# A change to a kernel

A Trainium2 kernel in raw Bass. Each change is traced through the code before it is run; then its result is given, and at the end why.

## The inputs

The reference program's inputs, by name, type and shape:

~~~text
L0_attn_x: float32 [32, 256, 128]
L0_attn_Wq: float32 [128, 128]
L0_attn_bq: float32 [128]
L0_attn_Wk: float32 [128, 128]
L0_attn_bk: float32 [128]
L0_attn_Wv: float32 [128, 128]
L0_attn_bv: float32 [128]
L0_attn_Wo: float32 [128, 128]
L0_attn_bo: float32 [128]
L0_ffn_w_router: float32 [128, 8]
L0_ffn_w1: float32 [8, 128, 256]
L0_ffn_w3: float32 [8, 128, 256]
L0_ffn_w2: float32 [8, 256, 128]
L0_ffn_sw1: float32 [128, 256]
L0_ffn_sw3: float32 [128, 256]
L0_ffn_sw2: float32 [256, 128]
~~~

## The kernel

This version passes the check below. Parts that the changes do not touch are left out, as marked.

~~~python
from contextlib import ExitStack
import concourse.bass as bass
from concourse import mybir
F32 = mybir.dt.float32
F32R = mybir.dt.float32r
BF16 = mybir.dt.bfloat16
U32 = mybir.dt.uint32
ALU = mybir.AluOpType
ACT = mybir.ActivationFunctionType
AX = mybir.AxisListType
P = 128
BANK = 512
NJ = 4
ROWS = P // NJ
EPS = 1e-5
MASKED = -3.0e38
def program(nc, x, wq, bq, wk, bk, wv, bv, wo, bo, w_router, w1, w3, w2, sw1, sw3, sw2, out):
    B, S, D = x.shape
    E, _, HID = w1.shape
    HD = 8
    H = D // HD
    NG = H // NJ
    SEQS = 2
    T = SEQS * S
    NT = T // P
    QT = S // P
    GROUPS = B // SEQS
    NE = E + 1
    NH = HID // P
    STEPS = NE * NH
    PAIRS = NG * SEQS * NJ // 2
    UNITS = SEQS * 3
    SLOTS = 4
    SCALE = float(HD) ** -0.5
    ONE = 3 * HD
    assert D == P and T == BANK and QT == 2 and NH == 2 and GROUPS % 2 == 0 and E == 8
    x_v = x.rearrange("(g s) (t p) d -> g p (s t) d", s=SEQS, p=P)
    out_v = out.rearrange("(g s) (t p) d -> g p (s t) d", s=SEQS, p=P)
    with ExitStack() as ctx:
        def sb(name, shape, dt=F32):
# ... lines 41 to 47 stand in the diff
        wraw = sb("wraw", [P, 4, P])
        wqk = sb("wqk", [P, 2, P])
        wqkhi, wqklo = sb("wqkhi", [P, 2, P], F32R), sb("wqklo", [P, 2, P], F32R)
        wvr = sb("wvr", [P, P + E])
        woT = sb("woT", [P, P])
        bqk = sb("bqk", [P, 2])
        bv_b, bo_b = sb("bv_b", [P, P]), sb("bo_b", [P, P])
        ident, identb = sb("ident", [P, P]), sb("identb", [P, P], BF16)
        causal = sb("causal", [P, 4, P], BF16)
        onerow = sb("onerow", [P, 1])
        iota8 = sb("iota8", [P, E])
        minushalf = sb("minushalf", [P, NT])
        xin = [sb(f"xin{i}", [P, NT, D]) for i in range(2)]
# ... lines 61 to 64 left out
        xT = [sb(f"xT{i}", [P, T]) for i in range(2)]
        xThi = [sb(f"xThi{i}", [P, T], F32R) for i in range(2)]
        xTlo = [sb(f"xTlo{i}", [P, T], F32R) for i in range(2)]
        qkhi = [sb(f"qkhi{i}", [P, T], F32R) for i in range(2)]
        qklo = [sb(f"qklo{i}", [P, T], F32R) for i in range(2)]
        qst = sb("qst", [P, NG, T], F32R)
        qm = sb("qm", [P, NG, T], F32R)
        kbd = sb("kbd", [P, NG, NJ, T], F32R)
        va = [sb(f"va{i}", [P, NT, H, ROWS]) for i in range(2)]
        mx = sb("mx", [P, NG, NT, NJ])
        mcol = sb("mcol", [P, 2, NT, P])
        pt = sb("pt", [P, SLOTS, 2, 3 * P])
        oT = sb("oT", [P, NG, T])
        rec, on = sb("rec", [P, NT, H]), sb("on", [P, NT, D])
# ... lines 79 to 82 left out
        gate1, gate2 = sb("gate1", [P, NT]), sb("gate2", [P, NT])
        hot1, hot2 = sb("hot1", [P, NT, E]), sb("hot2", [P, NT, E])
        cw1, cw2, cw = sb("cw1", [P, NT, E]), sb("cw2", [P, NT, E]), sb("cw", [P, NT, E])
        act1 = [sb(f"act1_{i}", [P, T]) for i in range(2)]
# ... lines 87 to 97 stand in the diff
        waited = sem("waited")
        x_in = [sem(f"x_in{i}") for i in range(2)]
        stored = [sem(f"stored{i}") for i in range(2)]
# ... lines 101 to 107 left out
        xT_copied = sem("xT_copied")
        xT_hi = sem("xT_hi")
        xT_split = sem("xT_split")
        qk_full = sem("qk_full")
        qk_hi = sem("qk_hi")
        qk_split = sem("qk_split")
        qk_stacked = sem("qk_stacked")
# ... lines 115 to 119 left out
        qk_scores = sem("qk_scores")
        max_done = sem("max_done")
# ... lines 122 to 124 left out
        kq_scores = sem("kq_scores")
        exp_done = sem("exp_done")
# ... lines 127 to 129 left out
        oN_full = sem("oN_full")
# ... lines 131 to 134 left out
        h1_full = sem("h1_full")
        h3_full = sem("h3_full")
        silu_done = sem("silu_done")
        hid_done = sem("hid_done")
        y_full = sem("y_full")
        y_added = sem("y_added")
# ... lines 141 to 154 stand in the diff
            return M[USES.index(use) % 2]
        def freed(use, n, group):
            at = USES.index(use)
            before = [k for k in range(at % 2, at, 2) if (group if USES[k] in FINISH else n) is not None]
            if before:
                kind, k = USES[before[-1]]
                base = n if (kind, k) not in FINISH else group
            elif group is None:
                return None
            else:
                kind, k = USES[len(USES) - 2 + at % 2]
                base = group
# ... lines 167 to 169 left out
        def bank_free(pe, use, n, group):
            wait = freed(use, n, group)
            if wait:
                pe.wait_ge(*wait)
# ... lines 174 to 180 left out
        def x_count(n, par):
            return None if n is None else 8 * n + (8 if par else 16)
        block = ctx.enter_context(nc.Block())
        @block.sync
# ... lines 185 to 194 stand in the diff
                    sp.dma_start(bqk[ROWS * j:ROWS * j + ROWS, n:n + 1],
                                 b[ROWS * j:ROWS * j + ROWS].rearrange("(g d) -> d g", d=HD),
# ... lines 197 to 226 stand in the diff
                    sp.dma_start(xin[par][:], x_v[bass.ds(n + 1, 1)].rearrange("o p t d -> (o p) t d"))\
                      .then_inc(x_in[par], 16)
                sp.wait_ge(y_added, 1 + YADDS * (group + 1))
                sp.dma_start(out_v[bass.ds(group, 1)].rearrange("o p t d -> (o p) t d"), res[par][:])\
                  .then_inc(stored[par], 16)
            over_groups(sp, step)
            for s in stored:
# ... lines 234 to 255 stand in the diff
                                        bo_b[:].unsqueeze(1).broadcast_to([P, NT, D]), ALU.add).then_inc(xres_done, 1)
# ... lines 257 to 266 stand in the diff
                diag = pt[:, p % SLOTS, :, 0:2 * P]
                nc.gpsimd.affine_select(out=diag, in_=diag, compare_op=ALU.is_ge, fill=0.0, base=0,
                                        pattern=[[0, 2], [0, 2], [1, P]], channel_multiplier=-1).then_inc(p_masked, 1)
            def step(n, group, par):
# ... lines 271 to 292 stand in the diff
            def hi_of_qk(n):
                for o in range(2):
                    act.wait_ge(qk_full, 2 * n + o + 1)
                    if o == 0 and not (isinstance(n, int) and n == 0):
                        act.wait_ge(qk_stacked, STACKS * n)
                    nc.scalar.activation(qkhi[o][:], bank(("qk", o))[:], ACT.Identity,
# ... lines 299 to 329 stand in the diff
                act.wait_ge(o_full, NG * group + g + 1)
                nc.scalar.activation(oT[:, g, :], Y[g % 2][:], ACT.Copy).then_inc(o_copied, 1)
            over_groups(act, step)
        @block.vector
# ... lines 334 to 361 stand in the diff
                    nc.vector.bn_stats(stats[:, t, :], xin[par][:, t, :]).then_inc(stats_done, 1)
                dve.wait_ge(stats_done, NT * (n + 1))
                dve.sem_inc(waited)
# ... lines 365 to 367 left out
                nc.vector.tensor_scalar(vareps[:], mv[:, :, 1], EPS, None, ALU.add).then_inc(var_done, 1)
            def norm_apply(n, par):
                dve.wait_ge(rstd_done, n + 1)
                for t in range(NT):
                    nc.vector.tensor_scalar(xn[:, t, :], xin[par][:, t, :], mv[:, t, 0:1], rstd[:, t:t + 1],
                                            ALU.subtract, ALU.mult).then_inc(xn_done, 1)
# ... lines 374 to 379 stand in the diff
                                               in1=qkhi[o][:].bitcast(F32), op0=ALU.add, op1=ALU.subtract)\
                  .then_inc(qk_split, 1)
            def copy_v(n, par, k):
                dve.wait_ge(vr_full, 2 * n + k + 1)
                src = bank(("vr", k))[:, 0:2 * (P + E)].rearrange("p (t c) -> p t c", t=2)
                for t in range(2):
                    last = nc.vector.tensor_tensor(va[par][:, 2 * k + t, :, 0:HD],
                                                   src[:, t, 0:P].rearrange("p (h d) -> p h d", d=HD),
                                                   bv_b[:].rearrange("p (h d) -> p h d", d=HD), ALU.add)
                last.then_inc(v_copied, 1)
                nc.vector.tensor_copy(lg[par][:, 2 * k:2 * k + 2, :], src[:, :, P:P + E]).then_inc(lg_copied, 1)
            def route_top(group, par):
                dve.wait_ge(lg_copied, 2 * (group + 1))
                dve.sem_inc(waited)
# ... lines 394 to 402 left out
            def route_gates(group):
# ... lines 404 to 410 left out
                nc.vector.tensor_scalar(gden[:], expgap[:], 1.0, None, ALU.add).then_inc(routed, 1)
# ... lines 412 to 414 left out
                nc.vector.tensor_tensor(cw1[:], hot1[:], gate1[:].unsqueeze(2).broadcast_to([P, NT, E]),
                                        ALU.mult)
                nc.vector.tensor_tensor(gate2[:], expgap[:], gate1[:], ALU.mult).then_inc(routed, 1)
                dve.wait_ge(routed, k + 5)
                nc.vector.tensor_tensor(cw2[:], hot2[:], gate2[:].unsqueeze(2).broadcast_to([P, NT, E]),
# ... lines 420 to 435 stand in the diff
                                        ALU.mult).then_inc(m_split, 1)
                dve.wait_ge(m_split, 2 * (NG * n + g) + 1)
                nc.vector.scalar_tensor_tensor(out=cols[:, :, :, ONE + 1].bitcast(F32R), in0=mx[:, g], scalar=-1.0,
                                               in1=cols[:, :, :, ONE], op0=ALU.mult,
                                               op1=ALU.subtract).then_inc(m_split, 1)
            def add_max(n, g):
# ... lines 442 to 447 stand in the diff
                r = rec[:, t, :].rearrange("p (g j) -> p g j", j=NJ)
                nc.vector.reciprocal(r, src[:, :, :, HD]).then_inc(rec_done, 1)
                dve.wait_ge(rec_done, NT * group + t + 1)
                nc.vector.tensor_tensor(on[:, t, :].rearrange("p (j g d) -> p g j d", g=NG, d=HD), src[:, :, :, 0:HD],
                                        r.unsqueeze(3).broadcast_to([P, NG, NJ, HD]), ALU.mult).then_inc(on_done, 1)
            def hidden(group, s):
                dve.wait_ge(h3_full, STEPS * group + s + 1)
                dve.wait_ge(silu_done, STEPS * group + s + 1)
                nc.vector.tensor_tensor(hid[s // NH % 2][:, s % NH, :], act1[s % 2][:], A[s % 2][:, 1, :],
                                        ALU.mult).then_inc(hid_done, 1)
            def add_expert(group, par, e):
                dve.wait_ge(y_full, NE * group + e + 1)
                if e == 0:
                    dve.wait_ge(xres_done, group + 1)
                if e < E:
                    for t in range(NT):
# ... lines 464 to 466 left out
                        nc.vector.scalar_tensor_tensor(out=acc[:, t, :], in0=Y[e % 2][:, t * D:(t + 1) * D],
                                                       scalar=cw[:, t, e:e + 1], in1=before[:, t, :],
                                                       op0=ALU.mult, op1=ALU.add).then_inc(y_added, 1)
                else:
                    dve.wait_ge(y_added, 1 + YADDS * group + NT * E)
                    dve.wait_ge(stored[par], 16 + 8 * group - (8 if par else 0))
                    nc.vector.tensor_tensor(res[par][:], acc[:], Y[e % 2][:].rearrange("p (t d) -> p t d", d=D),
# ... lines 474 to 524 stand in the diff
            last.then_inc(wT_ready, 1)
            def three(o, hi, lo, xhi, xlo):
                nc.tensor.matmul(o, hi, xhi, start=True, stop=False)
                nc.tensor.matmul(o, hi, xlo, start=False, stop=False)
                return nc.tensor.matmul(o, lo, xhi, start=False, stop=True)
            def transpose_x(n, group):
                bank_free(pe, ("xT", 0), n, group)
                pe.wait_ge(xn_done, NT * (n + 1))
                for t in range(NT):
                    last = nc.tensor.transpose(bank(("xT", 0))[:, t * P:(t + 1) * P], xn[:, t, :], ident[:])
                last.then_inc(xT_full, 1)
            def project_qk(n, group, par):
                pe.wait_ge(xT_split, n + 1)
                for o in range(2):
                    bank_free(pe, ("qk", o), n, group)
# ... lines 540 to 545 stand in the diff
                        last = nc.tensor.matmul(bank(("vr", k))[:, t * (P + E):(t + 1) * (P + E)],
# ... lines 547 to 579 stand in the diff
            def pair_scores(group, p):
                g, b, j0 = of_pair(p)
                if p == 0:
                    pe.wait_ge(hid_done, 1 + STEPS * group)
                if p % 4 == 0:
                    pe.wait_ge(qm_done, NG * group + g + 1)
                if p >= 2:
                    pe.wait_ge(exp_done, PAIRS * group + p - 1)
                for a in range(2):
                    o = A[p % 2][:, a, 0:3 * P].rearrange("p (c q) -> p c q", q=P)
                    for kt, columns in ((1, o[:, 0:2]), (0, o[:, 0:3:2])):
                        last = nc.tensor.matmul(columns, kbd[:, g, j0 + a, b * S + kt * P:b * S + (kt + 1) * P],
                                                qm[:, g, b * S:(b + 1) * S].rearrange("p (c q) -> p c q", q=P),
                                                start=True, stop=True)
                last.then_inc(kq_scores, 1)
            def pair_output(group, par, p):
# ... lines 596 to 599 left out
                if p % 4 == 0 and g >= 2:
                    pe.wait_ge(o_copied, NG * group + g - 1)
                pe.wait_ge(p_masked, PAIRS * group + p + 1)
                for a in range(2):
                    j = j0 + a
                    o = Y[g % 2][ROWS * j:ROWS * (j + 1), b * S:(b + 1) * S]
                    h = NG * j + g
                    pr = pt[:, p % SLOTS, a, :].rearrange("p (c q) -> p c q", q=P)
                    nc.tensor.matmul(o.rearrange("p (c q) -> p c q", q=P), va[par][:, QT * b, h, :], pr[:, 0:3:2],
                                     start=True, stop=False)
                    last = nc.tensor.matmul(o[:, P:2 * P], va[par][:, QT * b + 1, h, :], pr[:, 1],
# ... lines 611 to 628 stand in the diff
                else:
                    pe.wait_ge(y_added, 1 + YADDS * group + NT * (e - 1))
                pe.wait_ge(hid_done, 1 + STEPS * group + NH * (e + 1))
                if e == NE - 1:
                    pe.wait_ge(onT_copied, group + 1)
                for t in range(NT):
                    o, c = Y[e % 2][:, t * D:(t + 1) * D], slice(t * P, (t + 1) * P)
                    for hh in range(NH):
                        last = nc.tensor.matmul(o, hid[e % 2][:, hh, c], w2s[:, e, hh, :], start=(hh == 0),
                                                stop=(hh == NH - 1 and e < NE - 1))
# ... lines 639 to 652 stand in the diff
                for t in range(NT):
                    last = nc.tensor.transpose(bank(("onT", 0))[:, t * P:(t + 1) * P], on[:, t, :], ident[:])
                last.then_inc(onT_full, 1)
# ... lines 656 to 701 stand in the diff
        "L0_attn_bo", "L0_ffn_w_router", "L0_ffn_w1", "L0_ffn_w3", "L0_ffn_w2", "L0_ffn_sw1", "L0_ffn_sw3",
        "L0_ffn_sw2"]
def kernel(**inputs):
# ... lines 705 to 718 left out
~~~

## The check

Each version is built for the chip and then run in the instruction-level simulator with its race detector on. The run must end, and the outputs must be finite and agree with the reference within bounds. A version can fail by a data race, a semaphore race, a deadlock, NaN or inf, wrong values, a read of memory that it has not written, or a refusal by the build. The simulator fills memory that was never written with NaN and refuses most reads of bytes that still belong to an earlier tile.

## Change 1, to the kernel above

~~~diff
--- before.py
+++ after.py
@@ -41,7 +41,6 @@
             return ctx.enter_context(nc.sbuf_tensor(name, shape, dt))
         def sem(name):
             return ctx.enter_context(nc.semaphore(name))
-        w13 = sb("w13", [P, NE, HID])
         w1hi, w1lo = sb("w1hi", [P, NE, HID], F32R), sb("w1lo", [P, NE, HID], F32R)
         w3hi, w3lo = sb("w3hi", [P, NE, HID], F32R), sb("w3lo", [P, NE, HID], F32R)
         w2s = sb("w2s", [P, NE, NH, D])
@@ -87,11 +86,14 @@
         hid = [sb(f"hid{i}", [P, NH, T]) for i in range(2)]
         acc = sb("acc", [P, NT, D])
         res = [sb(f"res{i}", [P, NT, D]) for i in range(2)]
+        w1raw = pt[:].rearrange("p s a c -> p (s a c)")[:, 0:NE * HID].rearrange("p (e h) -> p e h", h=HID)
+        w3raw = w2s[:].rearrange("p e a d -> p e (a d)")
         A = [ctx.enter_context(nc.psum_tensor(f"A{i}", [P, 2, BANK], F32)) for i in range(2)]
         Y = [ctx.enter_context(nc.psum_tensor(f"Y{i}", [P, BANK], F32)) for i in range(2)]
         M = [ctx.enter_context(nc.psum_tensor(f"M{i}", [P, BANK], F32)) for i in range(2)]
-        d_watt, d_wexp, d_w2, d_bias = sem("d_watt"), sem("d_wexp"), sem("d_w2"), sem("d_bias")
-        c_pool, c_dve, c_ones = sem("c_pool"), sem("c_dve"), sem("c_ones")
+        d_watt, d_w1, d_w3, d_w2, d_bias = sem("d_watt"), sem("d_w1"), sem("d_w3"), sem("d_w2"), sem("d_bias")
+        c_ident, c_small, c_kzero = sem("c_ident"), sem("c_small"), sem("c_kzero")
+        c_va, c_zero, c_onerow, c_ones = sem("c_va"), sem("c_zero"), sem("c_onerow"), sem("c_ones")
         wT_ready, wT_copied = sem("wT_ready"), sem("wT_copied")
         wqk_hi, wqk_split = sem("wqk_hi"), sem("wqk_split")
         wexp_hi, wexp_split = sem("wexp_hi"), sem("wexp_split")
@@ -141,14 +143,18 @@
         STACKS = 16 * 2 * NJ * 3
         ROUTE = 2 * NT + 9
         YADDS = E * NT + 1
-        FIRST = 3
-        USES = [("xT", 0), ("qk", 0), ("qk", 1), ("vr", 0), ("vr", 1)]
+        PER_SLOT = 2
+        X_AT, V_AT, QK_AT = 2, 4, 7
+        FIRST = 4
+        SLOTS_G = UNITS // PER_SLOT
+        USES = [("xT", 0), ("vr", 0), ("vr", 1), ("qk", 0), ("qk", 1)]
         USES += [("oN", t) for t in range(NT)] + [("onT", 0)]
         FINISH = set(USES[5:])
-        for g in range(NG + 1):
+        for slot in range(NG * SLOTS_G + 1):
+            g, k = divmod(slot, SLOTS_G)
             if g < NG:
-                USES += [("scores", UNITS * g + k) for k in range(UNITS)]
-            if g > 0:
+                USES += [("scores", PER_SLOT * slot + u) for u in range(PER_SLOT)]
+            if g > 0 and k == 0:
                 USES += [("mT", g - 1)]
         assert len(USES) % 2 == 0
         def bank(use):
@@ -185,10 +191,9 @@
         def _(sp):
             for s in stored:
                 sp.sem_inc(s, 16)
+            sp.dma_start(xin[0][:], x_v[0]).then_inc(x_in[0], 16)
             for n, w in enumerate((wq, wk, wv, wo)):
                 sp.dma_start(wraw[:, n, :], w).then_inc(d_watt, 16)
-            sp.dma_start(xin[0][:], x_v[0]).then_inc(x_in[0], 16)
-            sp.dma_start(xin[1][:], x_v[1]).then_inc(x_in[1], 16)
             sp.dma_start(wvr[:, P:P + E], w_router).then_inc(d_watt, 16)
             for n, b in enumerate((bq, bk)):
                 for j in range(NJ):
@@ -197,30 +202,41 @@
                                  allow_slow_non_contiguous=True).then_inc(d_bias, 16)
             for b, t in ((bv, bv_b), (bo, bo_b)):
                 sp.dma_start(t[:], b.partition_broadcast(P)).then_inc(d_bias, 16)
-            sp.dma_start(w13[:, 0:E, :], w1.rearrange("e d h -> d e h")).then_inc(d_wexp, 16)
-            sp.dma_start(w13[:, E, :], sw1).then_inc(d_wexp, 16)
-            for e in range(E):
-                sp.dma_start(w2s[:, e], w2[e].rearrange("(a p) d -> p a d", p=P)).then_inc(d_w2, 16)
-            sp.dma_start(w2s[:, E], sw2.rearrange("(a p) d -> p a d", p=P)).then_inc(d_w2, 16)
-            def stack(n):
-                for o, (dst, parts) in enumerate(((qst, (qkhi, qkhi, qklo)), (kbd, (qkhi, qklo, qkhi)))):
-                    sp.wait_ge(qk_split, 2 * n + o + 1)
-                    for j in range(NJ):
-                        for r in range(3):
-                            at = ROWS * j + HD * r
-                            to = dst[at:at + HD] if o == 0 else dst[at:at + HD, :, j, :]
-                            sp.dma_start(to.bitcast(F32), parts[r][o][ROWS * j:ROWS * j + ROWS, :].bitcast(F32)).then_inc(qk_stacked, 16)
+            for raw, w, sw, there in ((w1raw, w1, sw1, d_w1), (w3raw, w3, sw3, d_w3)):
+                sp.dma_start(raw[:, 0:E, :], w.rearrange("e d h -> d e h")).then_inc(there, 16)
+                sp.dma_start(raw[:, E, :], sw).then_inc(there, 16)
+            sp.dma_start(xin[1][:], x_v[1]).then_inc(x_in[1], 16)
+            def stack(o, dst, parts):
+                for j in range(NJ):
+                    for r in range(3):
+                        at = ROWS * j + HD * r
+                        to = dst[at:at + HD] if o == 0 else dst[at:at + HD, :, j, :]
+                        sp.dma_start(to.bitcast(F32), parts[r][o][ROWS * j:ROWS * j + ROWS, :].bitcast(F32))\
+                          .then_inc(qk_stacked, 16)
+            def stack_q(n):
+                sp.wait_ge(qk_split, 2 * n + 1)
+                stack(0, qst, (qkhi, qkhi, qklo))
+            def stack_k(n, group):
+                sp.wait_ge(qk_split, 2 * n + 2)
+                sp.sem_inc(waited)
+                if group is None:
+                    sp.wait_ge(c_ones, NJ)
+                else:
+                    sp.wait_ge(kq_scores, PAIRS * (group + 1))
+                stack(1, kbd, (qkhi, qklo, qkhi))
             def step(n, group, par):
                 if group is None:
-                    sp.wait_ge(c_ones, NJ)
-                    stack(n)
-                    sp.wait_ge(wexp_split, 1)
-                    sp.dma_start(w13[:, 0:E, :], w3.rearrange("e d h -> d e h")).then_inc(d_wexp, 16)
-                    sp.dma_start(w13[:, E, :], sw3).then_inc(d_wexp, 16)
+                    sp.wait_ge(c_zero, 1)
+                    stack_q(n)
+                    stack_k(n, group)
+                    sp.wait_ge(wexp_split, 2)
+                    for e in range(E):
+                        sp.dma_start(w2s[:, e], w2[e].rearrange("(a p) d -> p a d", p=P)).then_inc(d_w2, 16)
+                    sp.dma_start(w2s[:, E], sw2.rearrange("(a p) d -> p a d", p=P)).then_inc(d_w2, 16)
                     return
                 if n is not None:
-                    sp.wait_ge(kq_scores, PAIRS * (group + 1))
-                    stack(n)
+                    stack_q(n)
+                    stack_k(n, group)
                 if n is not None and not (isinstance(n, int) and n == GROUPS - 1):
                     sp.wait_ge(xn_done, NT * (group + 1))
                     sp.wait_ge(xres_done, group + 1)
@@ -234,22 +250,20 @@
                 sp.wait_ge(s, 16 + 16 * GROUPS // 2)
         @block.gpsimd
         def _(pool):
-            nc.gpsimd.memset(ident[:], 0.0).then_inc(c_pool, 1)
-            nc.gpsimd.memset(identb[:], 0.0).then_inc(c_pool, 1)
-            nc.gpsimd.memset(causal[:], 0.0).then_inc(c_pool, 1)
-            pool.wait_ge(c_pool, 3)
-            for m in (ident, identb):
-                nc.gpsimd.affine_select(out=m[:], in_=m[:], compare_op=ALU.not_equal, fill=1.0, base=0,
-                                        pattern=[[-1, P]], channel_multiplier=1).then_inc(c_pool, 1)
+            nc.gpsimd.memset(ident[:], 0.0).then_inc(c_ident, 1)
+            nc.gpsimd.memset(identb[:], 0.0).then_inc(c_small, 1)
+            nc.gpsimd.memset(causal[:], 0.0).then_inc(c_small, 1)
+            pool.wait_ge(c_ident, 1)
+            nc.gpsimd.affine_select(out=ident[:], in_=ident[:], compare_op=ALU.not_equal, fill=1.0, base=0,
+                                    pattern=[[-1, P]], channel_multiplier=1).then_inc(c_ident, 1)
+            nc.gpsimd.memset(minushalf[:], -0.5).then_inc(c_small, 1)
+            pool.wait_ge(c_small, 3)
+            nc.gpsimd.affine_select(out=identb[:], in_=identb[:], compare_op=ALU.not_equal, fill=1.0, base=0,
+                                    pattern=[[-1, P]], channel_multiplier=1).then_inc(c_small, 1)
             nc.gpsimd.affine_select(out=causal[:], in_=causal[:], compare_op=ALU.is_ge, fill=MASKED, base=0,
-                                    pattern=[[0, 4], [-1, P]], channel_multiplier=1).then_inc(c_pool, 1)
+                                    pattern=[[0, 4], [-1, P]], channel_multiplier=1).then_inc(c_small, 1)
             nc.gpsimd.iota(iota8[:], pattern=[[1, E]], base=0, channel_multiplier=0,
-                           allow_small_or_imprecise_dtypes=True).then_inc(c_pool, 1)
-            nc.gpsimd.memset(minushalf[:], -0.5).then_inc(c_pool, 1)
-            nc.gpsimd.memset(qst[:].bitcast(F32), 0.0).then_inc(c_pool, 1)
-            nc.gpsimd.memset(kbd[:].bitcast(F32), 0.0).then_inc(c_pool, 1)
-            nc.gpsimd.memset(mcol[:], 0.0).then_inc(c_pool, 1)
-            pool.wait_ge(d_bias, 16 * (2 * NJ + 2))
+                           allow_small_or_imprecise_dtypes=True).then_inc(c_small, 1)
             def xres_of(n, par, count):
                 pool.wait_ge(x_in[par], count)
                 nc.gpsimd.tensor_tensor(xres[par][:], xin[par][:],
@@ -257,10 +271,6 @@
             def inverse_deviation(n):
                 pool.wait_ge(var_done, n + 1)
                 nc.gpsimd.tensor_tensor(rstd[:], vareps[:], minushalf[:], ALU.pow).then_inc(rstd_done, 1)
-            def split_x(n, par):
-                pool.wait_ge(xT_hi, n + 1)
-                nc.gpsimd.tensor_tensor(xTlo[par][:], xT[par][:], xThi[par][:].bitcast(F32),
-                                        ALU.subtract).then_inc(xT_split, 1)
             def mask(group, p):
                 pool.wait_ge(exp_done, PAIRS * group + p + 1)
                 pool.sem_inc(waited)
@@ -271,22 +281,19 @@
                 count = x_count(n, 1 - par)
                 if group is None:
                     inverse_deviation(n)
+                    nc.gpsimd.memset(kbd[:].bitcast(F32), 0.0).then_inc(c_kzero, 1)
+                    pool.wait_ge(d_bias, 16 * (2 * NJ + 2))
                     xres_of(n, 1 - par, count)
-                    split_x(n, 1 - par)
                     return
                 for p in range(PAIRS):
                     if p == 0 and n is not None:
                         inverse_deviation(n)
                     mask(group, p)
-                    if p == 5 and n is not None:
-                        xres_of(n, 1 - par, count)
-                    if p == 6 and n is not None:
-                        split_x(n, 1 - par)
+                if n is not None:
+                    xres_of(n, 1 - par, count)
             over_groups(pool, step)
         @block.scalar
         def _(act):
-            act.wait_ge(wT_copied, 2)
-            nc.scalar.activation(wqkhi[:], wqk[:], ACT.Copy).then_inc(wqk_hi, 1)
             def split_x(n, par):
                 act.wait_ge(xT_copied, n + 1)
                 nc.scalar.activation(xThi[par][:], bank(("xT", 0))[:], ACT.Copy).then_inc(xT_hi, 1)
@@ -299,31 +306,34 @@
                                          bias=bqk[:, o:o + 1]).then_inc(qk_hi, 1)
             def step(n, group, par):
                 if group is None:
+                    act.wait_ge(wT_copied, 2)
+                    nc.scalar.activation(wqkhi[:], wqk[:], ACT.Copy).then_inc(wqk_hi, 1)
+                    split_x(n, 1 - par)
                     act.wait_ge(d_bias, 16 * (2 * NJ + 2))
-                    split_x(n, 1 - par)
                     hi_of_qk(n)
-                    for k, hi in enumerate((w1hi, w3hi)):
-                        act.wait_ge(d_wexp, 32 * (k + 1))
-                        nc.scalar.activation(hi[:], w13[:], ACT.Copy).then_inc(wexp_hi, 1)
+                    for hi, raw, there in ((w1hi, w1raw, d_w1), (w3hi, w3raw, d_w3)):
+                        act.wait_ge(there, 32)
+                        nc.scalar.activation(hi[:], raw, ACT.Copy).then_inc(wexp_hi, 1)
                     return
                 for p in range(PAIRS):
                     act.wait_ge(kq_scores, PAIRS * group + p + 1)
                     nc.scalar.activation(pt[:, p % SLOTS], A[p % 2][:, :, 0:3 * P], ACT.Exp, scale=SCALE)\
                       .then_inc(exp_done, 1)
-                    if p == 2:
+                    if p == 1:
                         act.wait_ge(routed, ROUTE * group + 2 * NT + 2)
                         nc.scalar.activation(expgap[:], gap[:], ACT.Exp).then_inc(gap_exp, 1)
-                    if p == 5 and n is not None:
+                    if p == X_AT and n is not None:
                         split_x(n, 1 - par)
-                    if p == 9 and n is not None:
+                    if p == QK_AT + 1 and n is not None:
                         hi_of_qk(n)
                     if p % 4 == 2 and p > 4:
                         copy_o(act, group, p // 4 - 1)
-                copy_o(act, group, NG - 1)
                 for s in range(STEPS):
                     act.wait_ge(h1_full, STEPS * group + s + 1)
                     nc.scalar.activation(act1[s % 2][:], A[s % 2][:, 0, :], ACT.Silu).then_inc(silu_done, 1)
-                    if s == 3:
+                    if s == 0:
+                        copy_o(act, group, NG - 1)
+                    if s == 2:
                         act.wait_ge(onT_full, group + 1)
                         nc.scalar.activation(onT[:], bank(("onT", 0))[:], ACT.Copy).then_inc(onT_copied, 1)
             def copy_o(act, group, g):
@@ -334,28 +344,32 @@
         def _(dve):
             dve.sem_inc(hid_done)
             dve.sem_inc(y_added)
-            for i in range(2):
-                nc.vector.memset(va[i][:], 0.0).then_inc(c_dve, 1)
-            dve.wait_ge(c_dve, 2)
-            for i in range(2):
-                nc.vector.memset(va[i][:, :, :, HD:HD + 1], 1.0).then_inc(c_dve, 1)
-            dve.wait_ge(c_pool, 11)
-            nc.vector.tensor_reduce(onerow[:], ident[:].rearrange("p (j r) -> p j r", r=ROWS)[:, :, ONE:ONE + 2],
-                                    AX.XY, ALU.add).then_inc(c_dve, 1)
-            dve.wait_ge(wT_ready, 1)
-            for o in range(2):
-                nc.vector.tensor_copy(wqk[:, o, :].rearrange("p (j d g) -> p j g d", j=NJ, d=HD),
-                                      A[0][:, 0, o * P:(o + 1) * P].rearrange("p (j g d) -> p j g d", j=NJ, d=HD))\
-                  .then_inc(wT_copied, 1)
-            nc.vector.tensor_copy(wvr[:, 0:P], A[0][:, 0, 2 * P:3 * P]).then_inc(wT_copied, 1)
-            nc.vector.tensor_copy(woT[:], A[0][:, 0, 3 * P:4 * P]).then_inc(wT_copied, 1)
-            dve.wait_ge(wqk_hi, 1)
-            nc.vector.tensor_tensor(wqklo[:], wqk[:], wqkhi[:].bitcast(F32), ALU.subtract).then_inc(wqk_split, 1)
-            dve.wait_ge(c_dve, 5)
-            for j in range(NJ):
-                rows = slice(ROWS * j, ROWS * (j + 1))
-                nc.vector.tensor_scalar(kbd[rows, :, j, :], kbd[rows, :, j, :].bitcast(F32), onerow[rows, 0:1], None,
-                                        ALU.add).then_inc(c_ones, 1)
+            def attention_weights():
+                dve.wait_ge(wT_ready, 1)
+                for o in range(2):
+                    nc.vector.tensor_copy(wqk[:, o, :].rearrange("p (j d g) -> p j g d", j=NJ, d=HD),
+                                          A[0][:, 0, o * P:(o + 1) * P].rearrange("p (j g d) -> p j g d", j=NJ, d=HD))\
+                      .then_inc(wT_copied, 1)
+                nc.vector.tensor_copy(wvr[:, 0:P], A[0][:, 0, 2 * P:3 * P]).then_inc(wT_copied, 1)
+                nc.vector.tensor_copy(woT[:], A[0][:, 0, 3 * P:4 * P]).then_inc(wT_copied, 1)
+                dve.wait_ge(wqk_hi, 1)
+                nc.vector.tensor_tensor(wqklo[:], wqk[:], wqkhi[:].bitcast(F32), ALU.subtract).then_inc(wqk_split, 1)
+            def value_padding():
+                for i in range(2):
+                    nc.vector.memset(va[i][:], 0.0).then_inc(c_va, 1)
+                dve.wait_ge(c_va, 2)
+                for i in range(2):
+                    nc.vector.memset(va[i][:, :, :, HD:HD + 1], 1.0).then_inc(c_va, 1)
+            def ones_of_k():
+                dve.wait_ge(c_ident, 2)
+                nc.vector.tensor_reduce(onerow[:], ident[:].rearrange("p (j r) -> p j r", r=ROWS)[:, :, ONE:ONE + 2],
+                                        AX.XY, ALU.add).then_inc(c_onerow, 1)
+                dve.wait_ge(c_onerow, 1)
+                dve.wait_ge(c_kzero, 1)
+                for j in range(NJ):
+                    rows = slice(ROWS * j, ROWS * (j + 1))
+                    nc.vector.tensor_scalar(kbd[rows, :, j, :], kbd[rows, :, j, :].bitcast(F32), onerow[rows, 0:1],
+                                            None, ALU.add).then_inc(c_ones, 1)
             def norm_stats(n, par, count):
                 dve.wait_ge(x_in[par], count)
                 for t in range(NT):
@@ -374,6 +388,10 @@
             def copy_x(n, par):
                 dve.wait_ge(xT_full, n + 1)
                 nc.vector.tensor_copy(xT[par][:], bank(("xT", 0))[:]).then_inc(xT_copied, 1)
+            def lo_of_x(n, par):
+                dve.wait_ge(xT_hi, n + 1)
+                nc.vector.tensor_tensor(xTlo[par][:], xT[par][:], xThi[par][:].bitcast(F32),
+                                        ALU.subtract).then_inc(xT_split, 1)
             def lo_of_qk(n, o):
                 dve.wait_ge(qk_hi, 2 * n + o + 1)
                 nc.vector.scalar_tensor_tensor(out=qklo[o][:], in0=bank(("qk", o))[:], scalar=bqk[:, o:o + 1],
@@ -420,16 +438,17 @@
                                         ALU.mult).then_inc(routed, 1)
                 dve.wait_ge(routed, k + 6)
                 nc.vector.tensor_tensor(cw[:], cw1[:], cw2[:], ALU.add).then_inc(routed, 1)
-            def maxima(n, g):
-                for k in range(UNITS):
-                    b, u = divmod(k, 3)
-                    src = bank(("scores", UNITS * g + k))
-                    dve.wait_ge(qk_scores, UNITS * (NG * n + g) + k + 1)
-                    if u == 0:
-                        o, i = mx[:, g, QT * b, :], src[:].rearrange("p (j k) -> p j k", j=NJ)
-                    else:
-                        o, i = mx[:, g, QT * b + 1, 2 * u - 2:2 * u], src[:].rearrange("p (j k) -> p j k", j=2)
-                    nc.vector.reduce_max(o, i, AX.X).then_inc(max_done, 1)
+            def row_maxima(n, k):
+                b, u = divmod(k % UNITS, 3)
+                g = k // UNITS
+                src = bank(("scores", k))
+                dve.wait_ge(qk_scores, UNITS * NG * n + k + 1)
+                if u == 0:
+                    o, i = mx[:, g, QT * b, :], src[:].rearrange("p (j k) -> p j k", j=NJ)
+                else:
+                    o, i = mx[:, g, QT * b + 1, 2 * u - 2:2 * u], src[:].rearrange("p (j k) -> p j k", j=2)
+                nc.vector.reduce_max(o, i, AX.X).then_inc(max_done, 1)
+            def split_max(n, g):
                 cols = mcol[:, g % 2].rearrange("p t (j r) -> p t j r", r=ROWS)
                 dve.wait_ge(max_done, UNITS * (NG * n + g + 1))
                 nc.vector.tensor_scalar(cols[:, :, :, ONE].bitcast(F32R), mx[:, g], -1.0, None,
@@ -442,6 +461,15 @@
                 dve.wait_ge(mT_full, NG * n + g + 1)
                 nc.vector.tensor_tensor(qm[:, g, :], qst[:, g, :].bitcast(F32), bank(("mT", g))[:],
                                         ALU.add).then_inc(qm_done, 1)
+            def maxima(n, slot):
+                g, k = divmod(slot, SLOTS_G)
+                if g < NG:
+                    for u in range(PER_SLOT):
+                        row_maxima(n, PER_SLOT * slot + u)
+                    if k == SLOTS_G - 1:
+                        split_max(n, g)
+                if g > 0 and k == 0:
+                    add_max(n, g - 1)
             def normalise(group, t):
                 src = bank(("oN", t))[:].rearrange("p (g j r) -> p g j r", g=NG, r=ROWS)
                 dve.wait_ge(oN_full, NT * group + t + 1)
@@ -474,51 +502,54 @@
                                             ALU.add).then_inc(y_added, 1)
             def step(n, group, par):
                 count = x_count(n, 1 - par)
+                if group is None:
+                    value_padding()
                 if n is not None:
                     norm_stats(n, 1 - par, count)
-                if group is not None:
+                if group is None:
+                    for z in (qst[:].bitcast(F32), mcol[:]):
+                        nc.vector.memset(z, 0.0).then_inc(c_zero, 1)
+                else:
                     route_top(group, par)
                 if n is not None:
                     norm_apply(n, 1 - par)
-                if group is not None:
+                if group is None:
+                    attention_weights()
+                else:
                     route_gates(group)
                 if n is not None:
+                    copy_x(n, 1 - par)
+                    lo_of_x(n, 1 - par)
                     if group is None:
                         dve.wait_ge(d_bias, 16 * (2 * NJ + 2))
-                    copy_x(n, 1 - par)
+                    copy_v(n, 1 - par, 0)
+                    copy_v(n, 1 - par, 1)
                     lo_of_qk(n, 0)
                     lo_of_qk(n, 1)
-                    copy_v(n, 1 - par, 0)
-                    copy_v(n, 1 - par, 1)
-                if group is None:
-                    for g in range(NG):
-                        maxima(n, g)
-                        if g > 0:
-                            add_max(n, g - 1)
-                    add_max(n, NG - 1)
-                    for k, (hi, lo) in enumerate(((w1hi, w1lo), (w3hi, w3lo))):
+                if group is None:
+                    ones_of_k()
+                    for k, (lo, raw, hi) in enumerate(((w1lo, w1raw, w1hi), (w3lo, w3raw, w3hi))):
                         dve.wait_ge(wexp_hi, k + 1)
-                        nc.vector.tensor_tensor(lo[:], w13[:], hi[:].bitcast(F32), ALU.subtract).then_inc(wexp_split, 1)
+                        nc.vector.tensor_tensor(lo[:], raw, hi[:].bitcast(F32), ALU.subtract).then_inc(wexp_split, 1)
+                    for slot in range(NG * SLOTS_G + 1):
+                        maxima(n, slot)
                     return
                 for e in range(NE):
-                    hidden(group, NH * e)
-                    hidden(group, NH * e + 1)
+                    for hh in range(NH):
+                        s = NH * e + hh
+                        hidden(group, s)
+                        if e == 0:
+                            for t in range(hh * NT // NH, (hh + 1) * NT // NH):
+                                normalise(group, t)
+                        if n is not None and 0 <= s - FIRST <= NG * SLOTS_G:
+                            maxima(n, s - FIRST)
                     if e > 0:
                         add_expert(group, par, e - 1)
-                    if e == 0:
-                        for t in range(NT):
-                            normalise(group, t)
-                    if n is not None and FIRST <= e <= FIRST + NG:
-                        g = e - FIRST
-                        if g < NG:
-                            maxima(n, g)
-                        if g > 0:
-                            add_max(n, g - 1)
                 add_expert(group, par, NE - 1)
             over_groups(dve, step)
         @block.tensor
         def _(pe):
-            pe.wait_ge(c_pool, 11)
+            pe.wait_ge(c_ident, 2)
             pe.wait_ge(d_watt, 16 * 5)
             for k in range(4):
                 last = nc.tensor.transpose(A[0][:, 0, k * P:(k + 1) * P], wraw[:, k, :], ident[:])
@@ -540,6 +571,7 @@
                     three(bank(("qk", o))[:], wqkhi[:, o, :], wqklo[:, o, :], xThi[par][:], xTlo[par][:])\
                         .then_inc(qk_full, 1)
             def project_v(n, group, par):
+                pe.wait_ge(xT_copied, n + 1)
                 for k in range(2):
                     bank_free(pe, ("vr", k), n, group)
                     for t in range(2):
@@ -547,33 +579,39 @@
                                                 xT[par][:, (2 * k + t) * P:(2 * k + t + 1) * P], wvr[:],
                                                 start=True, stop=True)
                     last.then_inc(vr_full, 1)
-            def scores(n, group, g):
-                if g == 0:
+            def scores(n, group, k):
+                g = k // UNITS
+                b, u = divmod(k % UNITS, 3)
+                if k == 0:
                     pe.wait_ge(qk_stacked, STACKS * (n + 1))
-                for k in range(UNITS):
-                    b, u = divmod(k, 3)
-                    use = ("scores", UNITS * g + k)
-                    o = bank(use)
-                    bank_free(pe, use, n, group)
-                    at = b * S + (P if u else 0)
-                    q = qst[:, g, at:at + P]
-                    if u == 0:
-                        nc.tensor.matmul(o[:].rearrange("p (j k) -> p j k", j=NJ), q, kbd[:, g, :, at:at + P],
-                                         start=True, stop=False)
-                        last = nc.tensor.matmul(o[:].rearrange("p (j k) -> p j k", j=NJ), identb[:], causal[:],
-                                                start=False, stop=True)
-                    else:
-                        nc.tensor.matmul(o[:].rearrange("p (j k) -> p j k", j=2), q,
-                                         kbd[:, g, 2 * u - 2:2 * u, b * S:(b + 1) * S], start=True, stop=False)
-                        last = nc.tensor.matmul(o[:].rearrange("p (j k) -> p j k", j=2)[:, :, P:2 * P], identb[:],
-                                                causal[:, 0:2, :], start=False, stop=True)
-                    last.then_inc(qk_scores, 1)
+                o = bank(("scores", k))
+                bank_free(pe, ("scores", k), n, group)
+                at = b * S + (P if u else 0)
+                q = qst[:, g, at:at + P]
+                if u == 0:
+                    nc.tensor.matmul(o[:].rearrange("p (j k) -> p j k", j=NJ), q, kbd[:, g, :, at:at + P],
+                                     start=True, stop=False)
+                    last = nc.tensor.matmul(o[:].rearrange("p (j k) -> p j k", j=NJ), identb[:], causal[:],
+                                            start=False, stop=True)
+                else:
+                    nc.tensor.matmul(o[:].rearrange("p (j k) -> p j k", j=2), q,
+                                     kbd[:, g, 2 * u - 2:2 * u, b * S:(b + 1) * S], start=True, stop=False)
+                    last = nc.tensor.matmul(o[:].rearrange("p (j k) -> p j k", j=2)[:, :, P:2 * P], identb[:],
+                                            causal[:, 0:2, :], start=False, stop=True)
+                last.then_inc(qk_scores, 1)
             def transpose_max(n, group, g):
                 bank_free(pe, ("mT", g), n, group)
                 pe.wait_ge(m_split, 2 * (NG * n + g + 1))
                 for t in range(NT):
                     last = nc.tensor.transpose(bank(("mT", g))[:, t * P:(t + 1) * P], mcol[:, g % 2, t, :], ident[:])
                 last.then_inc(mT_full, 1)
+            def prepare_maxima(n, group, slot):
+                g, k = divmod(slot, SLOTS_G)
+                if g < NG:
+                    for u in range(PER_SLOT):
+                        scores(n, group, PER_SLOT * slot + u)
+                if g > 0 and k == 0:
+                    transpose_max(n, group, g - 1)
             def of_pair(p):
                 g, r = divmod(p, SEQS * 2)
                 return g, r // 2, (r % 2) * 2
@@ -611,18 +649,17 @@
                                             start=False, stop=True)
                 if p % 4 == 3:
                     last.then_inc(o_full, 1)
-            def up(group, par, e):
-                for hh in range(NH):
-                    s = NH * e + hh
-                    if s < 2:
-                        pe.wait_ge(exp_done, PAIRS * (group + 1) - 1 + s)
-                    else:
-                        pe.wait_ge(hid_done, STEPS * group + s)
-                    c = slice(hh * P, (hh + 1) * P)
-                    three(A[s % 2][:, 0, :], w1hi[:, e, c], w1lo[:, e, c], xThi[par][:], xTlo[par][:])\
-                        .then_inc(h1_full, 1)
-                    three(A[s % 2][:, 1, :], w3hi[:, e, c], w3lo[:, e, c], xThi[par][:], xTlo[par][:])\
-                        .then_inc(h3_full, 1)
+            def up(group, par, s):
+                e, hh = divmod(s, NH)
+                if s < 2:
+                    pe.wait_ge(exp_done, PAIRS * (group + 1) - 1 + s)
+                else:
+                    pe.wait_ge(hid_done, STEPS * group + s)
+                c = slice(hh * P, (hh + 1) * P)
+                three(A[s % 2][:, 0, :], w1hi[:, e, c], w1lo[:, e, c], xThi[par][:], xTlo[par][:])\
+                    .then_inc(h1_full, 1)
+                three(A[s % 2][:, 1, :], w3hi[:, e, c], w3lo[:, e, c], xThi[par][:], xTlo[par][:])\
+                    .then_inc(h3_full, 1)
             def down(group, e):
                 if e < 2:
                     pe.wait_ge(o_copied, NG * (group + 1) - 1 + e)
@@ -639,14 +676,14 @@
                     if e == NE - 1:
                         last = nc.tensor.matmul(o, onT[:, c], woT[:], start=False, stop=True)
                 last.then_inc(y_full, 1)
-            def attention_rows(n, group):
-                for t in range(NT):
-                    bank_free(pe, ("oN", t), n, group)
+            def attention_rows(n, group, t):
+                bank_free(pe, ("oN", t), n, group)
+                if t == 0:
                     pe.wait_ge(o_copied, NG * (group + 1))
-                    for g in range(NG):
-                        last = nc.tensor.transpose(bank(("oN", t))[:, g * P:(g + 1) * P], oT[:, g, t * P:(t + 1) * P],
-                                                   ident[:])
-                    last.then_inc(oN_full, 1)
+                for g in range(NG):
+                    last = nc.tensor.transpose(bank(("oN", t))[:, g * P:(g + 1) * P], oT[:, g, t * P:(t + 1) * P],
+                                               ident[:])
+                last.then_inc(oN_full, 1)
             def attention_columns(n, group):
                 bank_free(pe, ("onT", 0), n, group)
                 pe.wait_ge(on_done, NT * (group + 1))
@@ -656,46 +693,48 @@
             def step(n, group, par):
                 if group is None:
                     transpose_x(n, group)
+                    pe.wait_ge(wT_copied, 4)
+                    project_v(n, group, 1 - par)
                     pe.wait_ge(wqk_split, 1)
                     project_qk(n, group, 1 - par)
-                    pe.wait_ge(wT_copied, 4)
-                    project_v(n, group, 1 - par)
-                    for g in range(NG):
-                        scores(n, group, g)
-                        if g > 0:
-                            transpose_max(n, group, g - 1)
-                    transpose_max(n, group, NG - 1)
+                    pe.wait_ge(c_small, 6)
+                    for slot in range(NG * SLOTS_G + 1):
+                        if slot == SLOTS_G:
+                            pe.wait_ge(c_zero, 2)
+                        prepare_maxima(n, group, slot)
                     pe.wait_ge(wexp_split, 2)
                     pe.wait_ge(d_w2, 16 * NE)
-                    pe.wait_ge(c_dve, 4)
+                    pe.wait_ge(c_va, 4)
                     return
                 lag = 3
                 for p in range(PAIRS + lag):
                     if p < PAIRS:
                         pair_scores(group, p)
                     if n is not None:
-                        if p == 4:
+                        if p == X_AT:
                             transpose_x(n, group)
-                        if p == 8:
+                        if p == V_AT:
+                            project_v(n, group, 1 - par)
+                        if p == QK_AT:
                             project_qk(n, group, 1 - par)
-                        if p == 10:
-                            project_v(n, group, 1 - par)
+                    if p == PAIRS + lag - 2:
+                        up(group, par, 0)
                     if p >= lag:
                         pair_output(group, par, p - lag)
                 for e in range(NE):
-                    up(group, par, e)
+                    for hh in range(NH):
+                        s = NH * e + hh
+                        if s > 0:
+                            up(group, par, s)
+                        if e == 0:
+                            for t in range(hh * NT // NH, (hh + 1) * NT // NH):
+                                attention_rows(n, group, t)
+                        if s == 2:
+                            attention_columns(n, group)
+                        if n is not None and 0 <= s - FIRST <= NG * SLOTS_G:
+                            prepare_maxima(n, group, s - FIRST)
                     if e > 0:
                         down(group, e - 1)
-                    if e == 0:
-                        attention_rows(n, group)
-                    if e == 1:
-                        attention_columns(n, group)
-                    if n is not None and FIRST <= e <= FIRST + NG:
-                        g = e - FIRST
-                        if g < NG:
-                            scores(n, group, g)
-                        if g > 0:
-                            transpose_max(n, group, g - 1)
                 down(group, NE - 1)
             over_groups(pe, step)
 _INS = ["L0_attn_x", "L0_attn_Wq", "L0_attn_bq", "L0_attn_Wk", "L0_attn_bk", "L0_attn_Wv", "L0_attn_bv", "L0_attn_Wo",
~~~

### Trace

1. Hunks in order.
   - `w13` goes. `w1raw` becomes a view of `pt`, and `w3raw` a view of `w2s`.
   - `d_wexp` becomes `d_w1` and `d_w3`. `c_pool`/`c_dve` become `c_ident`, `c_small`, `c_kzero`, `c_va`, `c_zero`, `c_onerow`.
   - `USES` puts vr before qk and interleaves scores by slots of two units.
   - SP: new load order; `stack` splits into `stack_q` and `stack_k`.
   - Pool: constants reordered, `split_x` removed, `xres_of` moved last.
   - ACT: prologue order, new p positions, last `copy_o` after silu 0.
   - DVE: helpers, `lo_of_x`, the qst/mcol memsets, `maxima` per slot.
   - PE: scores per unit, `up` per step, `up(0)` at p = 17, rows split over s = 0 and 1.

2. Views. With NE = 9 and HID = 256, w1raw needs 2304 floats; `pt` has 4·2·384 = 3072. w2s has 9·2·128 = 2304, exactly w3raw. Shapes agree, and SBUF shrinks by 9216 bytes per partition.

3. Can exp overwrite w1raw too early? ACT reads it after `act.wait_ge(there, 32)`, and DVE after `wexp_hi`. PE waits `wexp_split` 2 before any `pair_scores`, and ACT's first exp waits `kq_scores`. That chain holds. For w2s, SP has `sp.wait_ge(wexp_split, 2)` before loading w2, and PE waits `d_w2` 144.

4. Constants.
   - ident: memset, wait 1, select; PE and DVE wait `c_ident` 2.
   - `c_small`: identb, causal, minushalf give 3, awaited before the selects; then 4, 5, 6. PE waits 6 before scores. minushalf is read by Pool behind wait 3.
   - iota8 is read by DVE in left-out routing lines, and DVE no longer waits for it directly. PE's wait for `c_small` 6 precedes every `qk_scores` increment, which DVE waits for in the prologue before its first `route_top`. Ordered.

5. Is mcol's memset ordered with `split_max` on the same engine? The Trainium skill's VectorE page warns that DRAIN does not make a same-engine read-after-write safe. The memset is followed by many DVE instructions. `split_max` waits `max_done` from later reductions on that strict FIFO queue, and also `c_onerow`. A completed later instruction covers the memset; routing already depends on this with `cw1`, which has no increment. PE waits `c_zero` 2 at slot 3, before transposing. qst: the first `c_zero` increment is qst's, and SP waits 1.

6. va: zeros are awaited by `c_va` 2, the ones column is disjoint from `0:HD`, and PE waits `c_va` 4. kbd: Pool memset, `c_kzero`, DVE adds ones, `c_ones` 4, then SP stacks.

7. `stack_q` no longer waits for `kq_scores`. Who still reads qst? Only `scores(n-1)` and `add_max(n-1)`; pair scores read `qm` and `kbd`. DVE did all of `add_max(n-1)`, after PE's qk_scores, before `lo_of_qk(n)`, whose `qk_split` SP awaits. `stack_k` keeps `sp.wait_ge(kq_scores, PAIRS * (group + 1))`. Total is 24 DMAs·16 = 384 = STACKS, and ACT overwrites qkhi only after STACKS·n.

8. Banks. Index: xT 0, vr 1, 2, qk 3, 4, oN 5–8, onT 9, scores 0 at 10. Slot 3 uses 16, 17, then mT0 at 18. mT1 is 25, mT2 32, mT3 37; length 38 is even. PE issues xT at p = 2, vr at 4, qk at 7, oN0/1 at s = 0, oN2/3 at s = 1, onT at s = 2, slots at s = 4..16. This equals the list order. scores 0 takes M0 after oN3, and scores 1 takes M1 after onT. The semaphore map in `freed` is left out and unchanged.
   With n None, oN0 (odd) falls back to index 37, and oN1 to index 36, both with base group. These were the last uses made for that group.

9. Prologue progress. DVE stats, Pool deviation, DVE xn, PE weight transposes, DVE `wT_copied`, ACT `wqk_hi`, DVE split, PE xT, DVE copy, ACT hi, DVE lo. PE `project_v` needs `wT_copied` 4 and `xT_copied`; `project_qk` needs `xT_split`. DVE then needs `qk_hi`, which ACT gives after `qk_full`. Then ones, w1/w3 splits, maxima. No wait points backward.

10. Steady trip, first pairs. ACT at p = 1 waits routed 2·NT+2, which `route_top` supplies before `norm_apply`. DVE `route_gates` waits for that exp, then `copy_x` waits `xT_full` from PE p = 2. ACT's `split_x` follows exp 2. PE at p = 4 needs `xT_copied`; at p = 7 `xT_split`, which DVE gives before `copy_v`. ACT at p = 8 waits `qk_full`, which PE issues after pair_scores(7), itself waiting for exp 6 only. No cycle.

11. A bank at p = 17: `up(0)` waits `exp_done` 16·group + 15, so exp 14, the last reader of A[0], is complete. `up(1)` waits for 16. pt slot reuse: pair_output(p-4) is issued in trip p-1, before pair_scores(p), and matmuls complete in program order. The last `copy_o` follows silu 0, whose `h1_full` is issued ahead of pair_output 14, and PE rows wait `o_copied` afterwards.

12. FFN. s = 0: hidden 0, normalise 0 and 1. s = 1: PE up(1), rows 2 and 3 on banks freed by rows 0 and 1. s = 2: columns wait on_done 4; ACT copies after silu 2. `down(0)` comes after s = 3 with hid_done 1+2 and o_copied 3. Middle s = 7: PE up(7), scores 6, 7, transpose mT0; its m_split came from DVE at s = 6. Last s = 16: slot 12 only transposes and adds g = 3. mcol[g%2] is rewritten at slot 3g+2, after add_max(g-2) at slot 3g-3 awaited `mT_full`.

13. xres moved last in Pool. `xres[1-par]` was last read in the previous group's first expert, before `hid_done` 1+STEPS·group gated p = 0. SP's reload of xin still waits `xres_done`. xTlo now comes from DVE after `xT_hi`; PE's earlier users of that parity precede `xT_full`.

14. va for `pair_output`: its left-out lines may wait; in any case qk's bank wait follows vr's copies on the in-order DVE.

15. Weighing: no fault found on the printed lines. The riskiest access is qst's overwrite by `stack_q` during attention, closed by `sp.wait_ge(qk_split, 2 * n + 1)`; next is w1raw in `pt`, closed by PE's `wexp_split` wait. The forecast is a pass, with residual risk in the left-out bank map and in the mcol memset's indirect order.

Verdict before the run: it passes the check (chance of passing: 85 in 100).

### Result

The version passed the check.

## Why change 1 passed

A near version failed with a semaphore race:

~~~text
SemaphoreRace: Activation (I-604) waits for semaphore $101 d_wexp >= 32, which can be met by SP (I-70) (incremented it to 16), SP (I-71) (incremented it to 32) and also by SP (I-72) (incremented it to 48), SP (I-73) (incremented it to 64): on hardware the wait may pass after either.
~~~

From that version to this one:

~~~diff
--- before.py
+++ after.py
@@ -92,5 +92,5 @@
         Y = [ctx.enter_context(nc.psum_tensor(f"Y{i}", [P, BANK], F32)) for i in range(2)]
         M = [ctx.enter_context(nc.psum_tensor(f"M{i}", [P, BANK], F32)) for i in range(2)]
-        d_watt, d_wexp, d_w2, d_bias = sem("d_watt"), sem("d_wexp"), sem("d_w2"), sem("d_bias")
+        d_watt, d_w1, d_w3, d_w2, d_bias = sem("d_watt"), sem("d_w1"), sem("d_w3"), sem("d_w2"), sem("d_bias")
         c_ident, c_small, c_kzero = sem("c_ident"), sem("c_small"), sem("c_kzero")
         c_va, c_zero, c_onerow, c_ones = sem("c_va"), sem("c_zero"), sem("c_onerow"), sem("c_ones")
@@ -203,7 +203,7 @@
             for b, t in ((bv, bv_b), (bo, bo_b)):
                 sp.dma_start(t[:], b.partition_broadcast(P)).then_inc(d_bias, 16)
-            for raw, w, sw in ((w1raw, w1, sw1), (w3raw, w3, sw3)):
-                sp.dma_start(raw[:, 0:E, :], w.rearrange("e d h -> d e h")).then_inc(d_wexp, 16)
-                sp.dma_start(raw[:, E, :], sw).then_inc(d_wexp, 16)
+            for raw, w, sw, there in ((w1raw, w1, sw1, d_w1), (w3raw, w3, sw3, d_w3)):
+                sp.dma_start(raw[:, 0:E, :], w.rearrange("e d h -> d e h")).then_inc(there, 16)
+                sp.dma_start(raw[:, E, :], sw).then_inc(there, 16)
             sp.dma_start(xin[1][:], x_v[1]).then_inc(x_in[1], 16)
             def stack(o, dst, parts):
@@ -312,6 +312,6 @@
                     act.wait_ge(d_bias, 16 * (2 * NJ + 2))
                     hi_of_qk(n)
-                    for k, (hi, raw) in enumerate(((w1hi, w1raw), (w3hi, w3raw))):
-                        act.wait_ge(d_wexp, 32 * (k + 1))
+                    for hi, raw, there in ((w1hi, w1raw, d_w1), (w3hi, w3raw, d_w3)):
+                        act.wait_ge(there, 32)
                         nc.scalar.activation(hi[:], raw, ACT.Copy).then_inc(wexp_hi, 1)
                     return
~~~

The easiest place to break is the expert-weight load. Removing `w13` gives w1 and w3 their own staging (`w1raw` in `pt`, `w3raw` in `w2s`), so SP now issues all four loads back to back.

The near version counted them all on `d_wexp`. Its message says that `>= 32` can be met by I-70 and I-71 and also by I-72 and I-73. That race rule comes from the message. The Trainium skill's DMA page gives the hardware ground: a DMA's increments arrive engine by engine, so later DMAs in flight can fill the count before an earlier one has landed. ACT could then copy a partly loaded `w1raw`. Chip effect: not run.

Here `then_inc(there, 16)` puts two loads on `d_w1` and two on `d_w3`, and `act.wait_ge(there, 32)` asks for the whole total of one semaphore, which no other DMA can fill.

The earlier passing kernel did share `d_wexp`, but SP issued the w3 loads only after `sp.wait_ge(wexp_split, 1)`. That increment follows ACT's wait for 32, so no later increment could meet it.

The aliases hold too: exp writes `pt`, and w2 overwrites `w2s`, only behind `wexp_split` 2.

The trace in hindsight. The forecast was right, but the trace closed only part of the risk. Step 3 quotes `act.wait_ge(there, 32)` without asking why there are two semaphores or which loads could fill the count, the near version's fault. Its alias ordering is sound.

Step 5 is false in "`split_max` waits `max_done` … and also `c_onerow`": `split_max` waits for `max_done` and `m_split`; the `c_onerow` wait is in `ones_of_k`, earlier on DVE.

Step 10 is false in "waiting for exp 6 only": `PAIRS * group + p - 1` at p = 7 is a count of 6, so the last exp needed is exp 5.

Step 8 rested on the left-out semaphore map in `freed`, and step 14 on left-out lines. The pass settles both doubts, and the mcol memset's order, for the checker.

To carry over. When a change removes a shared staging buffer and so the wait between two batches of DMA loads, check whether both batches still count on one semaphore. A wait for the first batch's partial total is then a race, unless something else orders the second batch's increments after that wait or after the first batch's increments, while one semaphore per batch, waited for in full, is not.
